# A change to a kernel

A Trainium2 kernel in raw Bass. Each change is traced through the code before it is run; then its result is given, and at the end why.

## The inputs

From the reference program:

~~~python
kernel_name = 'mk_gnn_resnorm_d4_gnn_r8_3b2ffe'
~~~

The reference program's inputs, by name, type and shape:

~~~text
x: float32 [6250, 256]
src: int32 [100000]
dst: int32 [100000]
edge_type_16: int32 [100000]
edge_type_8: int32 [100000]
L0_gnn_w1: float32 [256, 256]
L0_gnn_b1: float32 [256]
L0_gnn_g1: float32 [256]
L0_gnn_beta1: float32 [256]
L0_gnn_wr: float32 [256, 256]
L0_gnn_br: float32 [256]
L0_gnn_wroot: float32 [256, 256]
L0_gnn_w2: float32 [256, 256]
L0_gnn_b2: float32 [256]
L0_gnn_g2: float32 [256]
L0_gnn_beta2: float32 [256]
L1_gnn_W_rel: float32 [3, 8, 256, 256]
L1_gnn_W_root: float32 [3, 256, 256]
L1_gnn_bias: float32 [3, 256]
L2_gnn_relvectors: float32 [16, 256]
L2_gnn_w_ih: float32 [768, 256]
L2_gnn_w_hh: float32 [768, 256]
L2_gnn_b_ih: float32 [768]
L2_gnn_b_hh: float32 [768]
L3_gnn_W: float32 [256, 256]
L3_gnn_att_src: float32 [4, 64]
L3_gnn_att_dst: float32 [4, 64]
L3_gnn_bias: float32 [256]
L3_gnn_ln_gamma: float32 [256]
L3_gnn_ln_beta: float32 [256]
~~~

## The kernel

This version passes the check below. Parts that the changes do not touch are left out, as marked.

~~~python
from contextlib import ExitStack
import concourse.bass as bass
from concourse import mybir
F32 = mybir.dt.float32
BF16 = mybir.dt.bfloat16
I32 = mybir.dt.int32
ALU = mybir.AluOpType
ACT = mybir.ActivationFunctionType
AX = mybir.AxisListType.X
P = 128
N, D, E = 6250, 256, 100000
NT = -(-N // P)
NP = NT * P
LAST = N - (NT - 1) * P
EC = -(-E // P)
ELAST = E - (P - 1) * EC
TU = 7
TI = NT // TU
U = 16
HALF = U // 2
MAXCH = (P * EC + (NT + 1) * (P - 1)) // P
CI = -(-MAXCH // U)
NCH = CI * U
NB = NT + 1
SU = 16
SI = EC // SU
SREST = EC - SI * SU
R1, L1 = 8, 3
R2 = 16
H, F = 4, 64
G3 = 3 * D
KD = D // P
W3 = D + H
EPS = 1e-5
BIG = float(2 ** 100)
BANKS = 4
OHS = 4
OHB = 8
NPH = 8
assert NT == TU * TI and NCH == U * CI
class Link:
    def __init__(self, eng, sem):
        self.eng, self.sem, self.base, self.n = eng, sem, 0, 0
    def __call__(self, ins):
        self.n += 1
        ins.then_inc(self.sem, 1)
        self.eng.wait_ge(self.sem, self.base + self.n)
    def enter(self, i, per_trip):
        self.outer, self.per_trip = self.base + self.n, per_trip
        self.base, self.n = self.outer + per_trip * i, 0
    def leave(self, trips):
        assert self.n == self.per_trip, self.n
        self.base, self.n = self.outer + self.per_trip * trips, 0
def program(nc, a, out):
    ctx = ExitStack()
    with ctx:
        def sb(name, shape, dt=F32):
            return ctx.enter_context(nc.sbuf_tensor(name, shape, dt))
        def sem(name):
            return ctx.enter_context(nc.semaphore(name))
        def dram(name, shape, dt=F32):
            return nc.dram_tensor(name, shape, dt, kind="Internal").ap()
# ... lines 63 to 65 left out
        att_d = dram("att_d", [NP, W3])
        src_logit_d = dram("src_logit_d", [NP, H])
        X = sb("X", [P, NT, D])
        A = sb("A", [P, NT, W3])
        Y = sb("Y", [P, NT * D])
        Y3 = Y[:, :].rearrange("p (t d) -> p t d", d=D)
        edges = sb("edges", [P, 4, NCH], I32)
        edges_f = edges[:, :, :].bitcast(F32)
# ... lines 74 to 76 left out
        bucket_of = sb("bucket_of", [1, NCH], I32)
        wt = sb("wt", [P, 4, KD, D])
        rows0 = sb("rows0", [P, 7, D])
        col = sb("col", [P, P])
        ident = sb("ident", [P, P])
        ones = sb("ones", [P, P])
        big_ident = sb("big_ident", [P, H, P], BF16)
# ... lines 84 to 88 left out
        ps = ctx.enter_context(nc.psum_tensor("ps", [P, 8, 512], F32))
        aflat = A[:, :, :].rearrange("p t d -> p (t d)")
        def tmp(k, dt=F32):
            v = aflat[:, k * EC:(k + 1) * EC]
            return v if dt == F32 else v.bitcast(dt)
# ... lines 94 to 124 left out
        counts = Y[:, o2:o2 + NT * R2].rearrange("p (t r) -> p t r", r=R2)
# ... lines 126 to 144 left out
        o3 = KD * D
        att_s, att_t, bias3, gamma3, beta3 = (Y[:, o3 + k * D:o3 + (k + 1) * D] for k in range(5))
        o3 += 5 * D
        src_l, max_l, t_l, ex_l = (
            Y[:, o3 + k * NT * H:o3 + (k + 1) * NT * H].rearrange("p (t h) -> p t h", h=H) for k in range(4))
        o3 += 4 * NT * H
        dst_max = Y[:, o3:o3 + NT * 2 * H].rearrange("p (t h) -> p t h", h=2 * H)
        o3 += NT * 2 * H
        att_row = Y[:, o3:o3 + 2 * W3].rearrange("p (s d) -> p s d", s=2)
        o3 += 2 * W3
        att_tmp = Y[:, o3:o3 + D]
        o3 += D
        diag = Y[:, o3:o3 + 2 * H * P].rearrange("p (s h e) -> p s h e", s=2, h=H)
        o3 += 2 * H * P
        miss = Y[:, o3:o3 + OHS * P // 2].bitcast(BF16).rearrange("p (s n) -> p s n", s=OHS)
        o3 += OHS * P // 2
        red = Y[:, o3:o3 + H]
        o3 += 8
        ohT = Y[:, o3:o3 + 2 * P].rearrange("p (s e) -> p s e", s=2)
        o3 += 2 * P
        lg = Y[:, o3:o3 + 4 * 3 * H].rearrange("p (s k h) -> p s k h", s=4, k=3)
        o3 += 4 * 3 * H
        wrow = Y[:, o3:o3 + 4 * W3].rearrange("p (s d) -> p s d", s=4)
        o3 += 4 * W3
        ohb = Y[:, o3:o3 + OHB * P].rearrange("p (s n) -> p s n", s=OHB)
        o3 += OHB * P
        assert o3 <= NT * D
        sflat = stage[:, :, :].rearrange("p s d -> p (s d)")
        stats = sflat[:, 0:NT * 6].rearrange("p (t s) -> p t s", s=6)
# ... lines 174 to 200 left out
        s_evac = [sem(f"s_evac{k}") for k in range(NPH)]
# ... lines 202 to 214 left out
        s_g = [sem(f"s_g{k}") for k in range(U)]
# ... lines 216 to 221 left out
        s_rel_dve = sem("s_rel_dve")
# ... lines 223 to 234 left out
        s_att_out = [sem(f"s_att_out{k}") for k in range(2)]
        s_logit = sem("s_logit")
        s_diag = sem("s_diag")
        s_miss = sem("s_miss")
        s_spread = sem("s_spread")
        s_red = sem("s_red")
        s_maxed = sem("s_maxed")
        s_shift = sem("s_shift")
        s_self = sem("s_self")
        s_ohb = sem("s_ohb")
        s_oht = sem("s_oht")
        s_ohts = sem("s_ohts")
        s_dm = sem("s_dm")
        s_e = sem("s_e")
        s_ex = sem("s_ex")
        s_wr = sem("s_wr")
        s_mm3 = sem("s_mm3")
        s_add3 = sem("s_add3")
        s_out = sem("s_out")
        block = ctx.enter_context(nc.Block())
# ... lines 255 to 259 left out
        def all_rows(v):
            return v.rearrange("(o d) -> o d", o=1).broadcast_to([P, v.shape[0]])
        def over_tiles(v):
            return v.rearrange("p (o d) -> p o d", o=1).broadcast_to([P, NT, D])
        def tile_at(v, t, width=D):
            return v[:, bass.ds(t, 1), 0:width].rearrange("p o d -> p (o d)")
        def node_rows(table):
            return table.rearrange("(t p) d -> p t d", p=P)
        def before(j):
            return j if j == 0 else j - 1
        out_uses = [TI * ((TU + 1) // 2), TI * (TU // 2)]
        def buckets_of(engine, i):
            _, values = nc.values_load_multi_w_load_instructions(
                bucket_of[0:1, bass.ds(U * i, U)], engines=(engine,), min_val=0, max_val=NT - 1,
                skip_runtime_bounds_check_because="a bucket's number counts which of NT - 1 ends lie before a chunk")
            return values
        @block.sync
        def _(sp):
            sp.wait_ge(s_edge_pad, 4)
            for k, v in enumerate(edge_in):
# ... lines 280 to 297 left out
            def sweep_indices(order, word, used, ahead):
                with sp.Fori(0, CI) as i:
                    for h in range(2):
                        sp.wait_ge(used, ahead + U * i + HALF * (h + 1))
                        sp.dma_start(idx[:, HALF * h:HALF * (h + 1)],
                                     edges[:, word, bass.ds(U * i + HALF * h, HALF)]).then_inc(s_idx[h], 16)
# ... lines 304 to 309 left out
            def load_wrel(layer):
                for k in range(KD):
                    sp.dma_start(wrel[layer % 2][:, k], a["L1_gnn_W_rel"][layer, :, k * P:(k + 1) * P, :]
                                 .rearrange("r p d -> p r d")).then_inc(s_wrel[layer], 16)
# ... lines 314 to 345 left out
                        .then_inc(s_att_out[j % 2], 16)
            sp.wait_ge(s_logit, 1)
            sp.dma_start(node_rows(src_logit_d), src_l).then_inc(s_table, 16)
            sweep_indices(5, 0, s_diag, 0)
            sp.wait_ge(s_diag, U + NCH)
            sweep_indices(6, 0, s_wr, 0)
            sp.wait_ge(s_x, 4)
            sp.dma_start(node_rows(out[0:(NT - 1) * P, :]), X[:, 0:NT - 1, :]).then_inc(s_out, 16)
            sp.dma_start(out[(NT - 1) * P:N, :], X[0:LAST, NT - 1, :]).then_inc(s_out, 16)
            sp.wait_ge(s_out, 32)
        @block.gpsimd
        def _(pool):
# ... lines 358 to 361 left out
            pool.iota(col[:, :], pattern=[[1, P]], base=0, channel_multiplier=0,
                      allow_small_or_imprecise_dtypes=True).then_inc(s_const, 1)
            pool.iota(prow, pattern=[[1, 1]], base=0, channel_multiplier=1,
                      allow_small_or_imprecise_dtypes=True).then_inc(s_const, 1)
            pool.iota(iota_b, pattern=[[1, NB]], base=0, channel_multiplier=0,
                      allow_small_or_imprecise_dtypes=True).then_inc(s_const, 1)
            pool.iota(chunk_no, pattern=[[1, NCH]], base=0, channel_multiplier=0,
                      allow_small_or_imprecise_dtypes=True).then_inc(s_const, 1)
            pool.memset(ones[:, :], 1.0).then_inc(s_const, 1)
            pool.memset(X[:, NT - 1, :], 0.0).then_inc(s_x_pad, 1)
# ... lines 372 to 375 left out
            def scatter(k, s):
                pool.indirect_dma_start(
                    out=slots_d, out_offset=bass.IndirectOffsetOnAxis(ap=sc_idx[:, k:k + 1], axis=0),
                    in_=sc_pay[:, k, :], in_offset=None).then_inc(s, 16)
            half = SU // 2
            def stage_edges(at, h):
                link(pool.tensor_copy(sc_idx[:, half * h:half * (h + 1)], slot_row[:, bass.ds(at, half)]))
                link(pool.tensor_copy(sc_pay[:, half * h:half * (h + 1), :], payload[:, bass.ds(at, half), :]))
                pool.sem_inc(s_issue, 1)
                for k in range(half * h, half * (h + 1)):
                    scatter(k, s_sc[h])
# ... lines 387 to 402 left out
            def gathers(order, table, width, free, ahead):
                with pool.Fori(0, CI) as i:
                    for j in range(U):
                        if j % HALF == 0:
                            pool.wait_ge(s_idx[j // HALF], 16 * (CI * order + i + 1))
                        pool.wait_ge(free, ahead + U * i + j + 1)
                        pool.sem_inc(s_issue, 1)
                        pool.indirect_dma_start(
                            out=g[:, j, 0:width], out_offset=None, in_=table,
                            in_offset=bass.IndirectOffsetOnAxis(ap=idx[:, j:j + 1], axis=0)).then_inc(s_g[j], 16)
            for b in range(2):
                pool.wait_ge(s_out0[b], 16 * (1 + out_uses[b]))
# ... lines 415 to 419 left out
            pool.wait_ge(s_table, 16)
            gathers(4, rows_d, D, s_mm, NCH * 4)
            pool.wait_ge(s_table, 32)
            gathers(5, src_logit_d, H, s_diag, 0)
            for b in range(2):
                pool.wait_ge(s_att_out[b], 16 * (1 + out_uses[b]))
            pool.wait_ge(s_diag, U + NCH)
            gathers(6, att_d, W3, s_wr, 0)
        @block.scalar
        def _(act):
            def copy(o, v):
                return act.activation(o, v, ACT.Copy)
            act.sem_inc(s_diag, U)
            act.sem_inc(s_ohts, U)
            for s in s_turned + [s_rel_act]:
                act.sem_inc(s, 1)
            for k in range(4):
                act.wait_ge(s_turn_w, k + 1)
                copy(wt[:, k].rearrange("p k (b o) -> p k b o", b=KD),
                     ps[:, k, :].rearrange("p (b k o) -> p k b o", b=KD, k=KD)).then_inc(s_wt, 1)
            def turn_tiles(ph, staged, extra=None, begin=0):
                def put(i, j):
                    act.wait_ge(s_turn[ph], 1 + TU * i + before(j))
                    staged(j % 2, TU * i + j).then_inc(s_stage[ph], 1)
                with act.Fori(0, TI) as i:
                    put(i, 0)
                    for j in range(TU):
                        if j + 1 < TU:
                            put(i, j + 1)
                        act.wait_ge(s_turn[ph], 1 + TU * i + j + 1)
                        act.wait_ge(s_prod[ph], 1 + TU * i + before(j))
                        copy(turned[:, j % 2, :], ps[:, 6 + j % 2, 0:D]).then_inc(s_turned[ph], 1)
                        if extra:
                            extra(i, j)
            roots = [0]
            def root(v):
                roots[0] += 1
                act.wait_ge(s_var, roots[0])
                act.activation(v, v, ACT.Sqrt).then_inc(s_root, 1)
            def squares(k):
                with act.Fori(0, TI) as i:
                    for j in range(TU):
                        act.wait_ge(s_sq_used, 1 + NT * k + TU * i + before(j))
                        act.activation(turned[:, j % 2, :], tile_at(Y3, TU * i + j), ACT.Square).then_inc(s_sq, 1)
# ... lines 464 to 484 left out
                def rel_rows(i, j):
                    for q in (1, 3):
                        act.wait_ge(s_rel_mm, 4 * (NT * layer + TU * i + j) + q + 1)
                        if q == 1:
                            act.wait_ge(s_rel_out[j % 2], 16 * (
                                1 + out_uses[j % 2] * layer + ((TU + 1) // 2 if j % 2 == 0 else TU // 2) * i + j // 2))
                        copy(rel_out[:, j % 2, 2 * q:2 * q + 2, :].rearrange("p r d -> p (r d)"), ps[:, q, :])\
                            .then_inc(s_rel_act, 1)
# ... lines 493 to 509 left out
            def put2(i, j):
                act.wait_ge(s_turn[6], 1 + TU * i + before(j))
                copy(stage[:, j % 2, :], tile_at(A, TU * i + j))
                copy(cstage[:, j % 2, :], tile_at(counts, TU * i + j, R2))
                copy(stage2[:, j % 2, :], tile_at(X, TU * i + j)).then_inc(s_stage[6], 1)
            with act.Fori(0, TI) as i:
                put2(i, 0)
                for j in range(TU):
                    if j + 1 < TU:
                        put2(i, j + 1)
                    act.wait_ge(s_turn[6], 1 + TU * i + j + 1)
                    act.wait_ge(s_prod[6], 1 + TU * i + before(j))
                    copy(turned[:, j % 2, :], ps[:, 6 + j % 2, 0:D])
                    copy(turned2[:, j % 2, :], ps[:, 6 + j % 2, D:2 * D])
                    copy(cturned[:, j % 2, :], ps[0:R2, 4 + j % 2, 0:P]).then_inc(s_turned[6], 1)
                    act.wait_ge(s_rz, TU * i + j + 1)
                    act.activation(gates, gates, ACT.Sigmoid).then_inc(s_gates, 1)
# ... lines 527 to 531 left out
            with act.Fori(0, CI) as i:
                for j in range(U):
                    act.wait_ge(s_g[j], 16 * (CI * 5 + i + 1))
                    act.wait_ge(s_spread, U + U * i + j - 1)
                    for h in range(H):
                        ins = act.activation(diag[:, j % 2, h, :], ident[:, :], ACT.Copy, scale=g[:, j, h:h + 1])
                    ins.then_inc(s_diag, 1)
            act.wait_ge(s_shift, 1)
            act.activation(ex_l, t_l, ACT.Exp).then_inc(s_self, 1)
            with act.Fori(0, CI) as i:
                for k in range(U + 2):
                    if k < U:
                        act.wait_ge(s_oht, U * i + k + 1)
                        act.wait_ge(s_dm, U + U * i + k - 1)
                        copy(ohT[:, k % 2, :], ps[:, 4 + k % 2, 0:P]).then_inc(s_ohts, 1)
                    if k >= 2:
                        j = k - 2
                        act.wait_ge(s_e, U + U * i + j + 1)
                        act.wait_ge(s_mm3, U + U * i + j - 3)
                        act.activation(wrow[:, j % 4, D:W3], lg[:, j % 4, 2, :], ACT.Exp).then_inc(s_ex, 1)
            root(mv[:, :, 1])
            root(mv[:, :, 1])
        @block.tensor
        def _(pe):
# ... lines 556 to 570 left out
                def turn(i, j):
                    pe.wait_ge(s_stage[ph], TU * i + j + 1)
                    pe.wait_ge(s_turned[ph], 1 + TU * i + before(j))
                    for k in range(KD):
                        ins = pe.transpose(ps[:, 6 + j % 2, k * P:(k + 1) * P], stage[:, j % 2, k * P:(k + 1) * P],
                                           ident[:, :])
                    ins.then_inc(s_turn[ph], 1)
# ... lines 578 to 584 left out
            def product(o, b, w):
                for k in range(KD):
                    ins = pe.matmul(o, turned[:, b, k * P:(k + 1) * P], w[:, k, :], start=(k == 0), stop=(k == KD - 1))
                return ins
            def one_product(ph, w):
                def products(i, j):
                    pe.wait_ge(s_evac[ph], 1 + TU * i + before(j))
                    product(ps[:, j % 2, 0:D], j % 2, wt[:, w]).then_inc(s_prod[ph], 1)
                turn_tiles(ph, products)
# ... lines 594 to 614 left out
            def sums(order, width):
                with pe.Fori(0, CI) as i:
                    for j in range(U):
                        c = NCH * order + U * i + j
                        pe.wait_ge(s_oh, c + 1)
                        pe.wait_ge(s_g[j], 16 * (CI * order + i + 1))
                        pe.wait_ge(s_add, U + c - BANKS + 1)
                        pe.matmul(ps[:, j % BANKS, 0:width], oh[:, j % OHS, :], g[:, j, 0:width],
                                  start=True, stop=True).then_inc(s_mm, 1)
# ... lines 624 to 629 left out
            def two_products(i, j):
                pe.wait_ge(s_evac[1], 1 + TU * i + before(j))
                product(ps[:, j % 2, 0:D], j % 2, wt[:, 1])
                product(ps[:, 2 + j % 2, 0:D], j % 2, wt[:, 2]).then_inc(s_prod[1], 1)
# ... lines 634 to 681 left out
            def turn2(i, j):
                pe.wait_ge(s_stage[6], TU * i + j + 1)
                pe.wait_ge(s_turned[6], 1 + TU * i + before(j))
                for v, at in ((stage, 0), (stage2, D)):
                    for k in range(KD):
                        pe.transpose(ps[:, 6 + j % 2, at + k * P:at + (k + 1) * P], v[:, j % 2, k * P:(k + 1) * P],
                                     ident[:, :])
                pe.transpose(ps[0:R2, 4 + j % 2, 0:P], cstage[:, j % 2, :], ident[:, :]).then_inc(s_turn[6], 1)
            with pe.Fori(0, TI) as i:
                turn2(i, 0)
                for j in range(TU):
# ... lines 693 to 706 left out
                    for k in range(KD):
                        ins = pe.matmul(hid, turned2[:, b, k * P:(k + 1) * P], wt2[:, 1, k, 512:G3],
                                        start=(k == 0), stop=(k == KD - 1))
                    ins.then_inc(s_prod[6], 1)
            pe.wait_ge(s_att_out[0], 16)
            pe.wait_ge(s_gru, NT)
            def att_products(i, j):
                pe.wait_ge(s_evac[7], 1 + TU * i + before(j))
                product(ps[:, j % 2, 0:D], j % 2, w3).then_inc(s_prod[7], 1)
            turn_tiles(7, att_products)
            pe.wait_ge(s_evac[7], 1 + NT)
            with pe.Fori(0, CI) as i:
                for j in range(U):
                    c = U * i + j
                    pe.wait_ge(s_diag, U + c + 1)
                    pe.wait_ge(s_miss, c + 1)
                    pe.wait_ge(s_red, U + c - BANKS + 1)
                    o = ps[:, j % BANKS, :]
                    pe.matmul(o, ones[:, :], diag[:, j % 2].rearrange("p h e -> p (h e)"), start=True, stop=False)
                    pe.matmul(o, miss[:, j % OHS, :], big_ident[:, :, :].rearrange("p h e -> p (h e)"),
                              start=False, stop=True).then_inc(s_spread, 1)
            pe.wait_ge(s_self, 1)
            pe.wait_ge(s_acc0, 1)
            with pe.Fori(0, CI) as i:
                buckets = buckets_of(mybir.EngineType.PE, i)
                for k in range(U + 4):
                    if k < U:
                        pe.wait_ge(s_ohb, U * i + k + 1)
                        pe.wait_ge(s_ohts, U + U * i + k - 1)
                        pe.transpose(ps[:, 4 + k % 2, 0:P], ohb[:, k % OHB, :], ident[:, :]).then_inc(s_oht, 1)
                    if 1 <= k <= U:
                        j = k - 1
                        t = buckets[j]
                        pe.wait_ge(s_ohts, U + U * i + j + 1)
                        pe.wait_ge(s_e, U + U * i + j - 1)
                        pe.matmul(ps[:, 6 + j % 2, 0:2 * H], ohT[:, j % 2, :], tile_at(dst_max, t, 2 * H),
                                  start=True, stop=True).then_inc(s_dm, 1)
                    if k >= 4:
                        j = k - 4
                        pe.wait_ge(s_wr, U + U * i + j + 1)
                        pe.wait_ge(s_add3, U + U * i + j - BANKS + 1)
                        pe.matmul(ps[:, j % BANKS, 0:W3], ohb[:, j % OHB, :], wrow[:, j % 4, :], start=True, stop=True)\
                            .then_inc(s_mm3, 1)
        @block.vector
        def _(dve):
            link = Link(dve, s_dve)
            dve.sem_inc(s_add, U)
            dve.sem_inc(s_red, U)
            dve.sem_inc(s_e, U)
            dve.sem_inc(s_wr, U)
            dve.sem_inc(s_add3, U)
            for s in s_evac + [s_rel_dve, s_maxed]:
                dve.sem_inc(s, 1)
            dve.wait_ge(s_const, 5)
            dve.tensor_scalar(upper, col[:, :], prow, None, ALU.is_gt)
            dve.tensor_scalar(pmask, prow, float(LAST), None, ALU.is_lt)
            link(dve.tensor_scalar(ident[:, :], col[:, :], prow, None, ALU.is_equal))
            for h in range(H):
                ins = dve.tensor_scalar(big_ident[:, h, :], ident[:, :], BIG, None, ALU.mult)
            ins.then_inc(s_ident, 1)
            dst_i, src_i, rel_i, typ_i, int_w = (tmp(k, I32) for k in range(5))
            bucket, node, work, rank, pos = (tmp(k) for k in range(5, 10))
# ... lines 769 to 819 left out
            def evacuate(ph, take):
                with dve.Fori(0, TI) as i:
                    for j in range(TU):
                        dve.wait_ge(s_prod[ph], 1 + TU * i + j + 1)
                        take(i, j).then_inc(s_evac[ph], 1)
                dve.wait_ge(s_evac[ph], 1 + NT)
            roots = [0]
            def root(v):
                roots[0] += 1
                dve.sem_inc(s_var, 1)
                dve.wait_ge(s_root, roots[0])
                link(dve.reciprocal(v, v))
# ... lines 832 to 871 left out
                def one_hot(i, j):
                    c = NCH * order + U * i + j
                    dve.wait_ge(s_mm, U + c - OHS + 1)
                    if with_types:
                        dve.tensor_scalar(g[:, j, D:D + R2], col[:, 0:R2], edges_f[:, 3, bass.ds(U * i + j, 1)],
                                          None, ALU.is_equal)
                    dve.tensor_scalar(oh[:, j % OHS, :], col[:, :], edges_f[:, 2, bass.ds(U * i + j, 1)],
                                      None, ALU.is_equal).then_inc(s_oh, 1)
# ... lines 880 to 900 left out
            def take1(i, j):
                dve.tensor_tensor(tile_at(A, TU * i + j), ps[:, 2 + j % 2, 0:D], BR, ALU.add)
                dve.wait_ge(s_out0[j % 2], 16 * (1 + ((TU + 1) // 2 if j % 2 == 0 else TU // 2) * i + j // 2))
                return dve.tensor_copy(out0[:, j % 2, :], ps[:, j % 2, 0:D])
# ... lines 905 to 916 left out
                def take_rel(i, j):
                    t = NT * layer + TU * i + j
                    for q in (0, 2):
                        dve.wait_ge(s_rel_mm, 4 * t + q + 1)
                        if q == 0:
                            dve.wait_ge(s_rel_out[j % 2], 16 * (
                                1 + out_uses[j % 2] * layer + ((TU + 1) // 2 if j % 2 == 0 else TU // 2) * i + j // 2))
                        dve.tensor_copy(rel_out[:, j % 2, 2 * q:2 * q + 2, :].rearrange("p r d -> p (r d)"),
                                        ps[:, q, :]).then_inc(s_rel_dve, 1)
                    dve.wait_ge(s_prod[3 + layer], 1 + TU * i + j + 1)
                    return dve.tensor_tensor(tile_at(A, TU * i + j), ps[:, 4, 0:D], bias1[:, layer, :], ALU.add)
# ... lines 928 to 963 left out
            with dve.Fori(0, TI) as i:
                link.enter(i, 5 * TU)
                for j in range(TU):
                    t, b = TU * i + j, j % 2
                    dve.wait_ge(s_prod[7], 1 + t + 1)
                    dve.wait_ge(s_att_out[b], 16 * (1 + ((TU + 1) // 2 if b == 0 else TU // 2) * i + j // 2))
                    dve.tensor_scalar(tile_at(A, t), ps[:, b, 0:D], 1.0, None, ALU.mult)
                    dve.tensor_copy(att_row[:, b, 0:D], ps[:, b, 0:D])
# ... lines 972 to 978 left out
                link.leave(TI)
            dve.sem_inc(s_logit, 1)
            link(dve.tensor_copy(max_l, src_l))
            def misses(i, j):
                dve.wait_ge(s_spread, U + U * i + j - OHS + 1)
                dve.tensor_scalar(miss[:, j % OHS, :], col[:, :], edges_f[:, 2, bass.ds(U * i + j, 1)], -1.0,
                                  ALU.is_equal, ALU.add).then_inc(s_miss, 1)
            with dve.Fori(0, CI) as i:
                buckets = buckets_of(mybir.EngineType.DVE, i)
                misses(i, 0)
                misses(i, 1)
                for j in range(U):
                    if j + 2 < U:
                        misses(i, j + 2)
                    c, t = U * i + j, buckets[j]
                    dve.wait_ge(s_spread, U + c + 1)
                    dve.wait_ge(s_maxed, 1 + c)
                    dve.tensor_reduce(red, ps[:, j % BANKS, :].rearrange("p (h e) -> p h e", h=H), AX, ALU.max)\
                        .then_inc(s_red, 1)
                    dve.wait_ge(s_red, U + c + 1)
                    dve.tensor_tensor(tile_at(max_l, t, H), tile_at(max_l, t, H), red, ALU.max).then_inc(s_maxed, 1)
            dve.wait_ge(s_maxed, 1 + NCH)
            dst_l, m_l = dst_max[:, :, 0:H], dst_max[:, :, H:2 * H]
            link(dve.tensor_tensor(max_l, max_l, dst_l, ALU.add))
            link(dve.scalar_tensor_tensor(m_l, max_l, 0.2, max_l, ALU.mult, ALU.max))
# ... lines 1004 to 1007 left out
            dve.wait_ge(s_self, 1)
            link(dve.tensor_copy(A[:, :, D:W3], ex_l))
            a4 = A2.rearrange("p t (h f) -> p t h f", h=H)
            def by_head(v):
                return v.rearrange("p t (h o) -> p t h o", o=1).broadcast_to([P, NT, H, F])
            link(dve.tensor_tensor(a4, a4, by_head(ex_l), ALU.mult))
            dve.sem_inc(s_acc0, 1)
            with dve.Fori(0, CI) as i:
                link.enter(i, 2 * U)
                buckets = buckets_of(mybir.EngineType.DVE, i)
                for k in range(U + 5):
                    if k < U:
                        c = U * i + k
                        dve.wait_ge(s_mm3, U + c - OHB + 1)
                        dve.tensor_scalar(ohb[:, k % OHB, :], col[:, :], edges_f[:, 2, bass.ds(c, 1)], None,
                                          ALU.is_equal).then_inc(s_ohb, 1)
                    if 2 <= k < U + 2:
                        j, c = k - 2, U * i + k - 2
                        dve.wait_ge(s_dm, U + c + 1)
                        dve.wait_ge(s_g[j], 16 * (CI * 6 + i + 1))
                        l0, l1, l2 = (lg[:, j % 4, n, :] for n in range(3))
                        v = ps[:, 6 + j % 2, :]
                        link(dve.tensor_tensor(l0, g[:, j, D:W3], v[:, 0:H], ALU.add))
                        link(dve.scalar_tensor_tensor(l1, l0, 0.2, l0, ALU.mult, ALU.max))
                        dve.tensor_tensor(l2, l1, v[:, H:2 * H], ALU.subtract).then_inc(s_e, 1)
                    if 3 <= k < U + 3:
                        j, c = k - 3, U * i + k - 3
                        dve.wait_ge(s_ex, c + 1)
                        ex = wrow[:, j % 4, D:W3].rearrange("p (h o) -> p h o", o=1).broadcast_to([P, H, F])
                        dve.tensor_tensor(wrow[:, j % 4, 0:D].rearrange("p (h f) -> p h f", h=H),
                                          g[:, j, 0:D].rearrange("p (h f) -> p h f", h=H), ex, ALU.mult)\
                            .then_inc(s_wr, 1)
                    if k >= 5:
                        j, c = k - 5, U * i + k - 5
                        t = buckets[j]
                        dve.wait_ge(s_mm3, U + c + 1)
                        dve.wait_ge(s_add3, U + c)
                        dve.tensor_tensor(tile_at(A, t, W3), tile_at(A, t, W3), ps[:, j % BANKS, 0:W3], ALU.add)\
                            .then_inc(s_add3, 1)
                link.leave(CI)
            dve.wait_ge(s_add3, U + NCH)
            link(dve.tensor_scalar(A[:, :, D:W3], A[:, :, D:W3], 1e-16, None, ALU.add))
            link(dve.reciprocal(ex_l, A[:, :, D:W3]))
# ... lines 1051 to 1059 left out
_INS = ["x", "src", "dst", "edge_type_16", "edge_type_8"] + [f"L0_gnn_{n}" for n in (
# ... lines 1061 to 1064 left out
def kernel(**inputs):
# ... lines 1066 to 1070 left out
    for name in _INS:
        v = np.ascontiguousarray(inputs[name])
        arrays[f"in_{name}"] = v
        args[name] = nc.dram_tensor(f"in_{name}", v.shape, mybir.dt.from_np(v.dtype), kind="ExternalInput").ap()
    out = nc.dram_tensor("out", (N, D), F32, kind="ExternalOutput").ap()
# ... lines 1076 to 1079 left out
~~~

## The check

Each version is built for the chip and then run in the instruction-level simulator with its race detector on. The run must end, and the outputs must be finite and agree with the reference within bounds. A version can fail by a data race, a semaphore race, a deadlock, NaN or inf, wrong values, a read of memory that it has not written, or a refusal by the build. The simulator fills memory that was never written with NaN and refuses most reads of bytes that still belong to an earlier tile. The race detector takes semaphore waits and drains, with what follows from them, as order. Queue order serves between TensorE's matmuls and transposes, except in the row-tile case below; on another engine it does not order a compute instruction's write after an earlier compute instruction's read, whatever the distance. It also counts as data races, when nothing orders them, two engines on one PSUM bank and 32-partition quadrant, reads included; two matmuls from different row tiles of one tiling mode into one bank and quadrant; and two Pool instructions in which different Q7 cores both read or both write the same 16 partitions, the cores being counted from each operand's start partition. A wait on an engine's compute instruction covers its earlier compute instructions. Most reads of SBUF or PSUM bytes last written under another tensor's name are refused, padding included.

## Change 1, to the kernel above

~~~diff
--- before.py
+++ after.py
@@ -35,7 +35,10 @@
 BIG = float(2 ** 100)
 BANKS = 4
 OHS = 4
-OHB = 8
+RING = 4
+RING2 = 8
+LAGS = 10
+HA = 2
 NPH = 8
 assert NT == TU * TI and NCH == U * CI
 class Link:
@@ -154,20 +157,20 @@
         o3 += 2 * W3
         att_tmp = Y[:, o3:o3 + D]
         o3 += D
-        diag = Y[:, o3:o3 + 2 * H * P].rearrange("p (s h e) -> p s h e", s=2, h=H)
-        o3 += 2 * H * P
-        miss = Y[:, o3:o3 + OHS * P // 2].bitcast(BF16).rearrange("p (s n) -> p s n", s=OHS)
-        o3 += OHS * P // 2
-        red = Y[:, o3:o3 + H]
-        o3 += 8
-        ohT = Y[:, o3:o3 + 2 * P].rearrange("p (s e) -> p s e", s=2)
-        o3 += 2 * P
-        lg = Y[:, o3:o3 + 4 * 3 * H].rearrange("p (s k h) -> p s k h", s=4, k=3)
-        o3 += 4 * 3 * H
-        wrow = Y[:, o3:o3 + 4 * W3].rearrange("p (s d) -> p s d", s=4)
-        o3 += 4 * W3
-        ohb = Y[:, o3:o3 + OHB * P].rearrange("p (s n) -> p s n", s=OHB)
-        o3 += OHB * P
+        diag = Y[:, o3:o3 + RING * H * P].rearrange("p (s h e) -> p s h e", s=RING, h=H)
+        o3 += RING * H * P
+        miss = Y[:, o3:o3 + RING2 * P // 2].bitcast(BF16).rearrange("p (s n) -> p s n", s=RING2)
+        o3 += RING2 * P // 2
+        red = Y[:, o3:o3 + RING * H].rearrange("p (s h) -> p s h", s=RING)
+        o3 += RING * H
+        ohT = Y[:, o3:o3 + RING * P].rearrange("p (s e) -> p s e", s=RING)
+        o3 += RING * P
+        lg = Y[:, o3:o3 + RING * 3 * H].rearrange("p (s k h) -> p s k h", s=RING, k=3)
+        o3 += RING * 3 * H
+        wrow = Y[:, o3:o3 + RING2 * W3].rearrange("p (s d) -> p s d", s=RING2)
+        o3 += RING2 * W3
+        ohb = Y[:, o3:o3 + U * P].rearrange("p (s n) -> p s n", s=U)
+        o3 += U * P
         assert o3 <= NT * D
         sflat = stage[:, :, :].rearrange("p s d -> p (s d)")
         stats = sflat[:, 0:NT * 6].rearrange("p (t s) -> p t s", s=6)
@@ -235,6 +238,7 @@
         s_att_out = [sem(f"s_att_out{k}") for k in range(2)]
         s_logit = sem("s_logit")
         s_diag = sem("s_diag")
+        s_diag_dve = sem("s_diag_dve")
         s_miss = sem("s_miss")
         s_spread = sem("s_spread")
         s_red = sem("s_red")
@@ -245,9 +249,12 @@
         s_oht = sem("s_oht")
         s_ohts = sem("s_ohts")
         s_dm = sem("s_dm")
+        s_l0 = sem("s_l0")
+        s_l1 = sem("s_l1")
         s_e = sem("s_e")
         s_ex = sem("s_ex")
         s_wr = sem("s_wr")
+        s_wr_act = sem("s_wr_act")
         s_mm3 = sem("s_mm3")
         s_add3 = sem("s_add3")
         s_out = sem("s_out")
@@ -273,6 +280,18 @@
                 bucket_of[0:1, bass.ds(U * i, U)], engines=(engine,), min_val=0, max_val=NT - 1,
                 skip_runtime_bounds_check_because="a bucket's number counts which of NT - 1 ends lie before a chunk")
             return values
+        def trips(eng, trip):
+            trip(0, lambda k, lag: k >= lag, U)
+            with eng.Fori(1, CI) as i:
+                trip(i, lambda k, lag: True, U)
+            trip(CI, lambda k, lag: k < lag, LAGS)
+        def lagged_buckets(engine, i, lag):
+            first, last = isinstance(i, int) and i == 0, isinstance(i, int) and i == CI
+            at, n = (0, U - lag) if first else (U * i - lag, lag if last else U)
+            _, values = nc.values_load_multi_w_load_instructions(
+                bucket_of[0:1, bass.ds(at, n)], engines=(engine,), min_val=0, max_val=NT - 1,
+                skip_runtime_bounds_check_because="a bucket's number counts which of NT - 1 ends lie before a chunk")
+            return (0,) * lag + tuple(values) if first else values
         @block.sync
         def _(sp):
             sp.wait_ge(s_edge_pad, 4)
@@ -346,9 +365,9 @@
                         .then_inc(s_att_out[j % 2], 16)
             sp.wait_ge(s_logit, 1)
             sp.dma_start(node_rows(src_logit_d), src_l).then_inc(s_table, 16)
-            sweep_indices(5, 0, s_diag, 0)
-            sp.wait_ge(s_diag, U + NCH)
-            sweep_indices(6, 0, s_wr, 0)
+            sweep_indices(5, 0, s_spread, 0)
+            sp.wait_ge(s_spread, U + NCH)
+            sweep_indices(6, 0, s_mm3, 0)
             sp.wait_ge(s_x, 4)
             sp.dma_start(node_rows(out[0:(NT - 1) * P, :]), X[:, 0:NT - 1, :]).then_inc(s_out, 16)
             sp.dma_start(out[(NT - 1) * P:N, :], X[0:LAST, NT - 1, :]).then_inc(s_out, 16)
@@ -420,17 +439,17 @@
             pool.wait_ge(s_table, 16)
             gathers(4, rows_d, D, s_mm, NCH * 4)
             pool.wait_ge(s_table, 32)
-            gathers(5, src_logit_d, H, s_diag, 0)
+            gathers(5, src_logit_d, H, s_spread, 0)
             for b in range(2):
                 pool.wait_ge(s_att_out[b], 16 * (1 + out_uses[b]))
-            pool.wait_ge(s_diag, U + NCH)
-            gathers(6, att_d, W3, s_wr, 0)
+            pool.wait_ge(s_spread, U + NCH)
+            gathers(6, att_d, W3, s_mm3, 0)
         @block.scalar
         def _(act):
             def copy(o, v):
                 return act.activation(o, v, ACT.Copy)
-            act.sem_inc(s_diag, U)
             act.sem_inc(s_ohts, U)
+            act.sem_inc(s_ex, U)
             for s in s_turned + [s_rel_act]:
                 act.sem_inc(s, 1)
             for k in range(4):
@@ -532,23 +551,32 @@
             with act.Fori(0, CI) as i:
                 for j in range(U):
                     act.wait_ge(s_g[j], 16 * (CI * 5 + i + 1))
-                    act.wait_ge(s_spread, U + U * i + j - 1)
-                    for h in range(H):
-                        ins = act.activation(diag[:, j % 2, h, :], ident[:, :], ACT.Copy, scale=g[:, j, h:h + 1])
+                    act.wait_ge(s_spread, U + U * i + j - RING + 1)
+                    for h in range(H - 1):
+                        ins = act.activation(diag[:, j % RING, h, :], ident[:, :], ACT.Copy, scale=g[:, j, h:h + 1])
                     ins.then_inc(s_diag, 1)
             act.wait_ge(s_shift, 1)
             act.activation(ex_l, t_l, ACT.Exp).then_inc(s_self, 1)
-            with act.Fori(0, CI) as i:
-                for k in range(U + 2):
-                    if k < U:
-                        act.wait_ge(s_oht, U * i + k + 1)
-                        act.wait_ge(s_dm, U + U * i + k - 1)
-                        copy(ohT[:, k % 2, :], ps[:, 4 + k % 2, 0:P]).then_inc(s_ohts, 1)
-                    if k >= 2:
-                        j = k - 2
-                        act.wait_ge(s_e, U + U * i + j + 1)
-                        act.wait_ge(s_mm3, U + U * i + j - 3)
-                        act.activation(wrow[:, j % 4, D:W3], lg[:, j % 4, 2, :], ACT.Exp).then_inc(s_ex, 1)
+            def second_pass(i, due, steps):
+                for k in range(steps):
+                    if due(k, 0):
+                        c, s = U * i + k, k % RING
+                        act.wait_ge(s_oht, c + 1)
+                        act.wait_ge(s_dm, U + c - RING + 1)
+                        copy(ohT[:, s, :], ps[:, 4 + s, 0:P]).then_inc(s_ohts, 1)
+                    if due(k, 6):
+                        c, s, r = U * i + k - 6, (k - 6) % RING, (k - 6) % RING2
+                        act.wait_ge(s_e, U + c + 1)
+                        act.wait_ge(s_mm3, U + c - RING2 + 1)
+                        act.activation(wrow[:, r, D:W3], lg[:, s, 2, :], ACT.Exp).then_inc(s_ex, 1)
+                    if due(k, 7):
+                        c, j, r = U * i + k - 7, (k - 7) % U, (k - 7) % RING2
+                        act.wait_ge(s_ex, U + c + 1)
+                        for h in range(HA):
+                            ins = act.activation(wrow[:, r, h * F:(h + 1) * F], g[:, j, h * F:(h + 1) * F], ACT.Copy,
+                                                 scale=wrow[:, r, D + h:D + h + 1])
+                        ins.then_inc(s_wr_act, 1)
+            trips(act, second_pass)
             root(mv[:, :, 1])
             root(mv[:, :, 1])
         @block.tensor
@@ -718,44 +746,47 @@
             with pe.Fori(0, CI) as i:
                 for j in range(U):
                     c = U * i + j
-                    pe.wait_ge(s_diag, U + c + 1)
+                    pe.wait_ge(s_diag, c + 1)
+                    pe.wait_ge(s_diag_dve, c + 1)
                     pe.wait_ge(s_miss, c + 1)
-                    pe.wait_ge(s_red, U + c - BANKS + 1)
-                    o = ps[:, j % BANKS, :]
-                    pe.matmul(o, ones[:, :], diag[:, j % 2].rearrange("p h e -> p (h e)"), start=True, stop=False)
-                    pe.matmul(o, miss[:, j % OHS, :], big_ident[:, :, :].rearrange("p h e -> p (h e)"),
+                    pe.wait_ge(s_red, U + c - 8 + 1)
+                    o = ps[:, j % 8, :]
+                    pe.matmul(o, ones[:, :], diag[:, j % RING].rearrange("p h e -> p (h e)"), start=True, stop=False)
+                    pe.matmul(o, miss[:, j % RING2, :], big_ident[:, :, :].rearrange("p h e -> p (h e)"),
                               start=False, stop=True).then_inc(s_spread, 1)
             pe.wait_ge(s_self, 1)
             pe.wait_ge(s_acc0, 1)
-            with pe.Fori(0, CI) as i:
-                buckets = buckets_of(mybir.EngineType.PE, i)
-                for k in range(U + 4):
-                    if k < U:
-                        pe.wait_ge(s_ohb, U * i + k + 1)
-                        pe.wait_ge(s_ohts, U + U * i + k - 1)
-                        pe.transpose(ps[:, 4 + k % 2, 0:P], ohb[:, k % OHB, :], ident[:, :]).then_inc(s_oht, 1)
-                    if 1 <= k <= U:
-                        j = k - 1
-                        t = buckets[j]
-                        pe.wait_ge(s_ohts, U + U * i + j + 1)
-                        pe.wait_ge(s_e, U + U * i + j - 1)
-                        pe.matmul(ps[:, 6 + j % 2, 0:2 * H], ohT[:, j % 2, :], tile_at(dst_max, t, 2 * H),
+            def second_pass(i, due, steps):
+                buckets = lagged_buckets(mybir.EngineType.PE, i, 2)
+                for k in range(steps):
+                    if due(k, 9):
+                        c, j, r = U * i + k - 9, (k - 9) % U, (k - 9) % RING2
+                        pe.wait_ge(s_wr, c + 1)
+                        pe.wait_ge(s_wr_act, c + 1)
+                        pe.wait_ge(s_add3, U + c - BANKS + 1)
+                        pe.matmul(ps[:, j % BANKS, 0:W3], ohb[:, j, :], wrow[:, r, :], start=True, stop=True)\
+                            .then_inc(s_mm3, 1)
+                    if due(k, 0):
+                        c, s = U * i + k, k % RING
+                        pe.wait_ge(s_ohb, c + 1)
+                        pe.wait_ge(s_ohts, U + c - RING + 1)
+                        pe.transpose(ps[:, 4 + s, 0:P], ohb[:, k, :], ident[:, :]).then_inc(s_oht, 1)
+                    if due(k, 2):
+                        c, s = U * i + k - 2, (k - 2) % RING
+                        pe.wait_ge(s_ohts, U + c + 1)
+                        pe.wait_ge(s_e, U + c - RING + 1)
+                        pe.matmul(ps[:, 4 + s, 2 * P:2 * P + 2 * H], ohT[:, s, :], tile_at(dst_max, buckets[k], 2 * H),
                                   start=True, stop=True).then_inc(s_dm, 1)
-                    if k >= 4:
-                        j = k - 4
-                        pe.wait_ge(s_wr, U + U * i + j + 1)
-                        pe.wait_ge(s_add3, U + U * i + j - BANKS + 1)
-                        pe.matmul(ps[:, j % BANKS, 0:W3], ohb[:, j % OHB, :], wrow[:, j % 4, :], start=True, stop=True)\
-                            .then_inc(s_mm3, 1)
+            trips(pe, second_pass)
         @block.vector
         def _(dve):
             link = Link(dve, s_dve)
             dve.sem_inc(s_add, U)
             dve.sem_inc(s_red, U)
             dve.sem_inc(s_e, U)
-            dve.sem_inc(s_wr, U)
             dve.sem_inc(s_add3, U)
-            for s in s_evac + [s_rel_dve, s_maxed]:
+            dve.sem_inc(s_maxed, U)
+            for s in s_evac + [s_rel_dve]:
                 dve.sem_inc(s, 1)
             dve.wait_ge(s_const, 5)
             dve.tensor_scalar(upper, col[:, :], prow, None, ALU.is_gt)
@@ -979,25 +1010,35 @@
                 link.leave(TI)
             dve.sem_inc(s_logit, 1)
             link(dve.tensor_copy(max_l, src_l))
-            def misses(i, j):
-                dve.wait_ge(s_spread, U + U * i + j - OHS + 1)
-                dve.tensor_scalar(miss[:, j % OHS, :], col[:, :], edges_f[:, 2, bass.ds(U * i + j, 1)], -1.0,
-                                  ALU.is_equal, ALU.add).then_inc(s_miss, 1)
-            with dve.Fori(0, CI) as i:
-                buckets = buckets_of(mybir.EngineType.DVE, i)
-                misses(i, 0)
-                misses(i, 1)
-                for j in range(U):
-                    if j + 2 < U:
-                        misses(i, j + 2)
-                    c, t = U * i + j, buckets[j]
-                    dve.wait_ge(s_spread, U + c + 1)
-                    dve.wait_ge(s_maxed, 1 + c)
-                    dve.tensor_reduce(red, ps[:, j % BANKS, :].rearrange("p (h e) -> p h e", h=H), AX, ALU.max)\
-                        .then_inc(s_red, 1)
-                    dve.wait_ge(s_red, U + c + 1)
-                    dve.tensor_tensor(tile_at(max_l, t, H), tile_at(max_l, t, H), red, ALU.max).then_inc(s_maxed, 1)
-            dve.wait_ge(s_maxed, 1 + NCH)
+            def first_pass(i, due, steps):
+                buckets = lagged_buckets(mybir.EngineType.DVE, i, 5)
+                for k in range(steps):
+                    if due(k, 0):
+                        c = U * i + k
+                        dve.wait_ge(s_spread, U + c - RING2 + 1)
+                        dve.tensor_scalar(miss[:, k % RING2, :], col[:, :], edges_f[:, 2, bass.ds(c, 1)], -1.0,
+                                          ALU.is_equal, ALU.add).then_inc(s_miss, 1)
+                    if due(k, 1):
+                        c, j = U * i + k - 1, (k - 1) % U
+                        dve.wait_ge(s_g[j], 16 * (CI * 5 + (i if k >= 1 else i - 1) + 1))
+                        dve.wait_ge(s_spread, U + c - RING + 1)
+                        dve.tensor_scalar(diag[:, j % RING, H - 1, :], ident[:, :], g[:, j, H - 1:H], None, ALU.mult)\
+                            .then_inc(s_diag_dve, 1)
+                    if due(k, 4):
+                        c, j = U * i + k - 4, (k - 4) % U
+                        dve.wait_ge(s_spread, U + c + 1)
+                        dve.wait_ge(s_maxed, U + c - RING + 1)
+                        dve.tensor_reduce(red[:, j % RING, :], ps[:, j % 8, :].rearrange("p (h e) -> p h e", h=H),
+                                          AX, ALU.max).then_inc(s_red, 1)
+                    if due(k, 5):
+                        c, j = U * i + k - 5, (k - 5) % U
+                        t = buckets[k]
+                        dve.wait_ge(s_red, U + c + 1)
+                        dve.wait_ge(s_maxed, U + c)
+                        dve.tensor_tensor(tile_at(max_l, t, H), tile_at(max_l, t, H), red[:, j % RING, :], ALU.max)\
+                            .then_inc(s_maxed, 1)
+            trips(dve, first_pass)
+            dve.wait_ge(s_maxed, U + NCH)
             dst_l, m_l = dst_max[:, :, 0:H], dst_max[:, :, H:2 * H]
             link(dve.tensor_tensor(max_l, max_l, dst_l, ALU.add))
             link(dve.scalar_tensor_tensor(m_l, max_l, 0.2, max_l, ALU.mult, ALU.max))
@@ -1012,39 +1053,45 @@
                 return v.rearrange("p t (h o) -> p t h o", o=1).broadcast_to([P, NT, H, F])
             link(dve.tensor_tensor(a4, a4, by_head(ex_l), ALU.mult))
             dve.sem_inc(s_acc0, 1)
-            with dve.Fori(0, CI) as i:
-                link.enter(i, 2 * U)
-                buckets = buckets_of(mybir.EngineType.DVE, i)
-                for k in range(U + 5):
-                    if k < U:
+            def second_pass(i, due, steps):
+                buckets = lagged_buckets(mybir.EngineType.DVE, i, 10)
+                for k in range(steps):
+                    if due(k, 0):
                         c = U * i + k
-                        dve.wait_ge(s_mm3, U + c - OHB + 1)
-                        dve.tensor_scalar(ohb[:, k % OHB, :], col[:, :], edges_f[:, 2, bass.ds(c, 1)], None,
+                        dve.wait_ge(s_mm3, U + c - U + 1)
+                        dve.tensor_scalar(ohb[:, k, :], col[:, :], edges_f[:, 2, bass.ds(c, 1)], None,
                                           ALU.is_equal).then_inc(s_ohb, 1)
-                    if 2 <= k < U + 2:
-                        j, c = k - 2, U * i + k - 2
+                    if due(k, 3):
+                        c, j, s = U * i + k - 3, (k - 3) % U, (k - 3) % RING
+                        dve.wait_ge(s_g[j], 16 * (CI * 6 + (i if k >= 3 else i - 1) + 1))
                         dve.wait_ge(s_dm, U + c + 1)
-                        dve.wait_ge(s_g[j], 16 * (CI * 6 + i + 1))
-                        l0, l1, l2 = (lg[:, j % 4, n, :] for n in range(3))
-                        v = ps[:, 6 + j % 2, :]
-                        link(dve.tensor_tensor(l0, g[:, j, D:W3], v[:, 0:H], ALU.add))
-                        link(dve.scalar_tensor_tensor(l1, l0, 0.2, l0, ALU.mult, ALU.max))
-                        dve.tensor_tensor(l2, l1, v[:, H:2 * H], ALU.subtract).then_inc(s_e, 1)
-                    if 3 <= k < U + 3:
-                        j, c = k - 3, U * i + k - 3
-                        dve.wait_ge(s_ex, c + 1)
-                        ex = wrow[:, j % 4, D:W3].rearrange("p (h o) -> p h o", o=1).broadcast_to([P, H, F])
-                        dve.tensor_tensor(wrow[:, j % 4, 0:D].rearrange("p (h f) -> p h f", h=H),
-                                          g[:, j, 0:D].rearrange("p (h f) -> p h f", h=H), ex, ALU.mult)\
+                        dve.tensor_tensor(lg[:, s, 0, :], ps[:, 4 + s, 2 * P:2 * P + H], g[:, j, D:W3], ALU.add)\
+                            .then_inc(s_l0, 1)
+                    if due(k, 4):
+                        c, s = U * i + k - 4, (k - 4) % RING
+                        dve.wait_ge(s_l0, c + 1)
+                        dve.scalar_tensor_tensor(lg[:, s, 1, :], lg[:, s, 0, :], 0.2, lg[:, s, 0, :], ALU.mult, ALU.max)\
+                            .then_inc(s_l1, 1)
+                    if due(k, 5):
+                        c, s = U * i + k - 5, (k - 5) % RING
+                        dve.wait_ge(s_l1, c + 1)
+                        dve.wait_ge(s_ex, U + c - RING + 1)
+                        dve.tensor_tensor(lg[:, s, 2, :], lg[:, s, 1, :], ps[:, 4 + s, 2 * P + H:2 * P + 2 * H],
+                                          ALU.subtract).then_inc(s_e, 1)
+                    if due(k, 8):
+                        c, j, r = U * i + k - 8, (k - 8) % U, (k - 8) % RING2
+                        dve.wait_ge(s_ex, U + c + 1)
+                        ex = wrow[:, r, D + HA:W3].rearrange("p (h o) -> p h o", o=1).broadcast_to([P, H - HA, F])
+                        dve.tensor_tensor(wrow[:, r, HA * F:D].rearrange("p (h f) -> p h f", f=F),
+                                          g[:, j, HA * F:D].rearrange("p (h f) -> p h f", f=F), ex, ALU.mult)\
                             .then_inc(s_wr, 1)
-                    if k >= 5:
-                        j, c = k - 5, U * i + k - 5
-                        t = buckets[j]
+                    if due(k, 10):
+                        c, j, t = U * i + k - 10, (k - 10) % U, buckets[k]
                         dve.wait_ge(s_mm3, U + c + 1)
                         dve.wait_ge(s_add3, U + c)
                         dve.tensor_tensor(tile_at(A, t, W3), tile_at(A, t, W3), ps[:, j % BANKS, 0:W3], ALU.add)\
                             .then_inc(s_add3, 1)
-                link.leave(CI)
+            trips(dve, second_pass)
             dve.wait_ge(s_add3, U + NCH)
             link(dve.tensor_scalar(A[:, :, D:W3], A[:, :, D:W3], 1e-16, None, ALU.add))
             link(dve.reciprocal(ex_l, A[:, :, D:W3]))
~~~

### Trace

**Step 1. Hunks, in order.**
- Constants: `OHB` goes; `RING=4`, `RING2=8`, `LAGS=10` and `HA=2` arrive.
- Y layout: `diag` 4 slots, `miss` 8, `red` 4, `ohT` 4, `lg` 4, `wrow` 8, `ohb` 16.
- Semaphores: `s_diag_dve`, `s_l0`, `s_l1` and `s_wr_act` are new.
- `trips` and `lagged_buckets` run a skewed pipeline across loop trips.
- SP and Pool: orders 5 and 6 are paced by `s_spread` and `s_mm3`, formerly by `s_diag` and `s_wr`.
- ACT: the `s_diag` seed goes and `s_ex` is seeded with U. Three heads of `diag` stay here. The second pass copies from bank `4 + s` and multiplies two heads.
- PE: the first pass uses 8 banks. In the second pass the transpose and the `dst_max` product share bank `4 + s`, at columns 0:128 and 256:264.
- DVE: the `s_wr` seed goes and `s_maxed` is seeded with U. Both passes are skewed, and the logit chain is split at lags 3, 4 and 5.

**Step 2. Space in Y.** NT*D = 12544 words. Before `diag`, o3 = 512+1280+784+392+520+256 = 3744. Adding 2048, 512, 16, 512, 48, 2080 and 2048 gives 11008. The assert holds.

**Step 3. Skew bounds.** The first trip runs k = 0..15 with `k >= lag`. The middle trips run everything. The tail runs k = 0..9 with `k < lag`, which finishes every lag up to 10. For DVE lag 10, the first trip has `(0,)*10` plus 6 values, so `buckets[10]` is chunk 0. A middle trip loads from 16i-10, so `buckets[k]` is chunk 16i+k-10. The tail loads 10 values, read only for k < 10. PE lag 2 and first-pass lag 5 follow the same arithmetic. No index leaves its range.

**Step 4. First pass.** Does `spread(c)` overwrite a live bank? It waits `s_red >= U + c - 7`, so reduce(c-8) is done. `diag` slot c%4 is rewritten by ACT and DVE only after `s_spread >= U + c - 3`, so spread(c-4) is done. The two engines write different heads, and PE waits on both counters. `miss` waits for spread(c-8). `red` slot c%4 waits for maxed(c-4), and the max update waits `s_red` and `s_maxed >= U + c`. Gather j reuses `g` after spread(c-16), which PE issues only after both `diag` counters. These accesses are ordered.

**Step 5. Gathers of order 6.** `s_mm3` for c-16 comes after `s_wr` and `s_wr_act` of that chunk, and so after `l0`. `g` is free by then. The `s_mm3` and `s_spread` seeds are in left-out lines; the printed old waits already carry the U.

**Step 6. SBUF rings of the second pass.** `ohT` copy(c+4) waits for dm(c). `lg`: l0(c+4) waits dm(c+4), which waits `s_e >= U + c + 1`, so l2(c) and its predecessors are done. l2(c+4) waits `s_ex >= U + c + 1`, so ex(c) has read its slot. `wrow`: ex(c) waits mm3(c-8), and both multipliers wait for ex(c). `ohb(c)` waits mm3(c-16). The ACT scale operand is covered by a wait on `s_ex` on its own engine.

**Step 7. Does the second pass stall?** PE step n waits wr(n-9) from DVE step n-1, which needs dm(n-4) from PE step n-2 and mm3(n-11) from PE step n-2. It also waits wr_act(n-9) from ACT step n-2, which needs oht(n-2) and e(n-8). Every dependence points to an earlier step, so no cycle appears.

**Step 8. Bank 4+s, PE against DVE.** Chunks c and c+4 share the bank. Is transpose(c+4) ordered with l0(c) and l2(c)? l0(c) is at DVE step c+3, before ohb(c+4) at step c+4, on which the transpose waits. l2(c) comes at DVE step c+5, after `l0(c+2)`, which waits `s_dm >= U + c + 3`. PE issues transpose(c+4) and then dm(c+2), both in step c+4, so the dm increment covers the transpose. The transpose lies between the two reads and is ordered with both. It writes only 0:128, so the values at 256:264 survive. As the Trainium skill's PSUM page says, a first matmul clears bits and not data.

**Step 9. Bank 4+s, ACT against DVE.** Is `copy(ohT[:, s, :], ps[:, 4 + s, 0:P])` of chunk c+4 ordered with l2(c), which reads `ps[:, 4 + s, 2 * P + H:2 * P + 2 * H]`? Take c = 0 and bank 4.
- ACT copy(4) waits `s_oht >= 5` and `s_dm >= 16+4-4+1 = 17`. transpose(4) needs `s_ohb >= 5`, from DVE step 4, and `s_ohts >= 17`, from copy(0). dm(0) needs copy(0). ACT has not yet waited on any `s_e`, since ex(0) is at its step 6. Nothing puts l2(0), at DVE step 5, before copy(4).
- DVE l2(0) waits `s_l1 >= 1` and `s_ex >= 16+0-4+1 = 13`, which the seed meets. Before it, l0(2) waits `s_dm >= 19`. dm(2) waits `s_ohts >= 19`, meaning copy(2), and no later copy. Nothing puts copy(4) before l2(0).

The middle trips are no better. The most recent ACT work known before l2(c) comes through mm3(c-5), with wr_act(c-5) at ACT step c+2, and through ohts(c+2), also step c+2. copy(c+4) is at ACT step c+4. In the other direction, ACT before step c+4 has waited at most for e(c-3).

**Step 10. Do disjoint columns excuse it?** They do not. The Trainium skill's PSUM page puts the collision at bank × quadrant, ScalarE read with VectorE read included, even with disjoint columns. Both reads span all 128 partitions of one bank. The old code kept the copy in banks 4 and 5 and the DVE reads in banks 6 and 7.

**Step 11. Other reads of these banks.** l0(c) against copy(c+4) is ordered through ohb(c+4). dm(c) against copy(c) is ordered by `s_ohts`, and dm(c) against copy(c+4) by `s_dm`. Banks 0 to 3 carry only mm3 and the DVE add, ordered by `s_mm3` and `s_add3`. Step 9 is the only open pair.

**Step 12. Weighing.** Values would stay right in the arithmetic, no stall is found and space suffices. The unordered ACT and DVE reads of one bank appear from chunks 0 and 4 on, and close in time: transpose(4) releases the copy, while dm(2) just behind it releases the DVE sequence leading to l2(0). The forecast is a data race in the form of a PSUM bank conflict in the second pass.

Verdict before the run: it fails with a data race (chance of passing: 10 in 100).

### Result

The version failed with a data race.

~~~text
PsumBankConflict: PSUM bank conflict (core 0): DVE READ(ps) and the earlier Activation READ(ps) both use PSUM bank 4, partitions 0-31, and nothing orders them: the earlier instruction is Activation instruction #3996 and engine DVE is only synchronized with Activation instructions through #3994.
Prior Instruction I-3654 : ACT Activation wait:S[s_dm]>=17 out=[dt.float32@Y_set+6320:[[12544, 128], [1, 128]]] in=[dt.float32@ps_set+2048:[[4096, 128], [1, 128]], 0, 1, 0] func=ActivationFunctionType.Copy  update:S[s_ohts]++1
Current Instruction I-12652 : DVE TensorTensor wait:S[s_ex]>=13 out=[dt.float32@Y_set+6840:[[12544, 128], [1, 4]]] in=[dt.float32@Y_set+6836:[[12544, 128], [1, 4]], dt.float32@ps_set+2308:[[4096, 128], [1, 4]]] op=AluOpType.subtract  update:S[s_e]++1
Prior Instruction Traceback:
  File 
~~~

## Trying a fix

Step 9 found this: #3996 is ACT's copy(4), waiting `s_dm` >= 17; DVE's read is l2(0), waiting `s_ex` >= 13, and DVE's knowledge of ACT ends at #3994. Bank 4 needs an order between l2(c) and copy(c+4), here l2(c) first. A wait on `s_e` supplies it and keeps the shared-bank layout.

~~~diff
--- before.py
+++ after.py
@@ -564,4 +564,5 @@
                         act.wait_ge(s_oht, c + 1)
                         act.wait_ge(s_dm, U + c - RING + 1)
+                        act.wait_ge(s_e, U + c - RING + 1)
                         copy(ohT[:, s, :], ps[:, 4 + s, 0:P]).then_inc(s_ohts, 1)
                     if due(k, 6):
~~~

Copy(c) now waits for l2(c-4); with the seed U, the first four copies pass at once. That subtract is at DVE step c+1 and needs dm(c-2) from PE step c, which needs copy(c-2), and ex(c-8) from ACT step c-2. Neither needs copy(c), so no cycle arises. No space changes. The remaining risk is a fault that the first message hid, such as one resting on left-out lines or on the transpose between two reads. Chance of passing: 82 in 100.

The patched version passed the check.

The pass confirms that the wait on `s_e` closes the bank conflict and that the first message hid no second fault that the check finds. By the code it cures the fault; the patched version was not run on a chip. It gives up only ACT's freedom to run copy(c) before l2(c-4), and the shared-bank layout stays. "The first four copies pass at once" is true of the new wait alone: they still wait for `s_oht`. The trace found no other unordered pair on these banks, and the pass agrees.

## Why change 1 failed

The deciding rule, two engines on one bank and quadrant with reads included, is in the check's text and the message. The Trainium skill's PSUM page measures it on trn2: ScalarE and VectorE reads that overlap mostly return wrong data. Before the change, separate banks for transposes and products protected these lines. A chip would be harmed if the reads overlap in time (not run).

The trace in hindsight. The forecast was right, and step 9 decided it. Step 2's layout is confirmed: 3744+2048+512+16 = 6320, the printed address of `ohT`. Step 7 is false where it says "Every dependence points to an earlier step": the transpose of chunk k waits for `s_ohb` from DVE's same step k, and ACT's copy waits for `s_oht` from PE's same step k. No cycle follows, since DVE's step k needs ACT and PE only from earlier steps. With the added wait, ACT's copy at step k also needs the subtract of DVE's step k+1. Up to that subtract DVE needs ACT only through step k-2, directly or by way of PE's step k, so there is still no cycle, and the patched version ran to its end. Step 5 noted that the `s_spread` and `s_mm3` seeds are left out. The failing run did not test the final values; the patched version's pass does, for both passes.

To carry over. When a change makes two engines share one PSUM bank and quadrant, check each access of the one, read or write, against each access of the other, those of the next chunk in that bank included. Disjoint columns do not separate them.
